# Feed-forward phase: the transpose of the quantised hidden activations moves from TensorE, PSUM and ScalarE to DMA transposes on the SP queue, and SP's load/store schedule is reordered around it

A Trainium2 kernel in raw Bass, reviewed for correctness before it was run.

## The reference

~~~python
import numpy as np
import jax
import jax.numpy as jnp
def _softmax(x, axis=-1):
    return jax.nn.softmax(x, axis=axis)
def _gelu(x):
    return jax.nn.gelu(x, approximate=True)
def _silu(x):
    return jax.nn.silu(x)
def _sigmoid(x):
    return jax.nn.sigmoid(x)
def _layernorm(x, axis=-1, eps=1e-05):
    m = jnp.mean(x, axis=axis, keepdims=True)
    v = jnp.var(x, axis=axis, keepdims=True)
    return (x - m) / jnp.sqrt(v + eps)
def _scatter_add(tgt, idx, src, axis=0):
    return tgt.at[idx].add(src)
def _segment_sum(src, seg, n):
    return jax.ops.segment_sum(src, seg, n)
kernel_name = 'mk_xattn_ffn_d1_seqx_r4_1746db'
def setup_inputs(seed: int=0):
    np.random.seed(seed)
    _w = jnp.asarray
    def _rec_inputs():
        import jax
        import jax.numpy as jnp
        _rk = jax.random.key(seed)
        x = -0.0003929 + 0.9999 * jax.random.normal(jax.random.fold_in(_rk, 1), (16, 100, 512), jnp.float32)
        _lenS = 100 - jax.random.randint(jax.random.fold_in(_rk, 7), (16,), 0, max(1, 100 // 4) + 1, jnp.int32)
        _lenS2 = 361 - jax.random.randint(jax.random.fold_in(_rk, 8), (16,), 0, max(1, 361 // 4) + 1, jnp.int32)
        _ctx_1024P = jax.random.normal(jax.random.fold_in(_rk, 11), (16, 16, 256), jnp.float32)
        _ctx_1024c = jax.random.dirichlet(jax.random.fold_in(_rk, 511), 0.3 * jnp.ones((16,), jnp.float32), (16, 361))
        _ctx_1024t = jnp.einsum('bsk,bkd->bsd', _ctx_1024c, _ctx_1024P)
        _ctx_1024t = _ctx_1024t * jax.lax.rsqrt(jnp.mean(jnp.square(_ctx_1024t)) + 1e-12) * 0.953939
        ctx_1024 = 0.000227908 + 0.99994 * (_ctx_1024t + 0.3 * jax.random.normal(jax.random.fold_in(_rk, 611), (16, 361, 256), jnp.float32))
        return (x, ctx_1024)
    x, ctx_1024 = _rec_inputs()
    def _L0_xattn_setup():
        import jax, jax.numpy as jnp
        import numpy as np
        EPS = 1e-05
        def rmsnorm(x, g, eps=EPS):
            var = jnp.mean(jnp.square(x), axis=-1, keepdims=True)
            return x * jax.lax.rsqrt(var + eps) * g
        key = jax.random.key(seed)
        ks = jax.random.split(key, 8)
        B, Sq, Skv = (2, 1024, 128)
        dim, cdim, H, D = (512, 256, 16, 128)
        inner = H * D
        s = lambda f: 1.0 / np.sqrt(f)
        return {'hidden_states': jax.random.normal(ks[0], (B, Sq, dim), jnp.float32), 'encoder_hidden_states': jax.random.normal(ks[1], (B, Skv, cdim), jnp.float32), 'Wq': jax.random.normal(ks[2], (dim, inner), jnp.float32) * s(dim), 'Wk': jax.random.normal(ks[3], (cdim, inner), jnp.float32) * s(cdim), 'Wv': jax.random.normal(ks[4], (cdim, inner), jnp.float32) * s(cdim), 'Wo': jax.random.normal(ks[5], (inner, dim), jnp.float32) * s(inner), 'gq': jnp.ones((D,), jnp.float32), 'gk': jnp.ones((D,), jnp.float32)}
    _L0_xattn_all = _L0_xattn_setup()
    _L0_xattn_in = {k: v for k, v in _L0_xattn_all.items() if k in ('Wq', 'Wk', 'Wv', 'Wo', 'gq', 'gk')}
    del _L0_xattn_all
    def _L0_ffn_setup():
        import jax, jax.numpy as jnp
        import numpy as np
        EPS = 1e-05
        def fwht(x):
            orig_shape = x.shape
            n = orig_shape[-1]
            x = x.reshape(-1, n)
            h = 1
            while h < n:
                x = x.reshape(-1, n // (2 * h), 2, h)
                a, b = (x[:, :, 0, :], x[:, :, 1, :])
                x = jnp.stack([a + b, a - b], axis=2).reshape(-1, n)
                h *= 2
            return (x * (1.0 / np.sqrt(n))).reshape(orig_shape)
        def act_quant(x):
            scale = 127.0 / jnp.clip(jnp.max(jnp.abs(x), axis=-1, keepdims=True), EPS)
            q = jnp.clip(jnp.round(x * scale), -128.0, 127.0) / scale
            return x + jax.lax.stop_gradient(q - x)
        def weight_quant(w):
            scale = jnp.clip(jnp.mean(jnp.abs(w)), EPS)
            q = jnp.clip(jnp.round(w / scale), -1.0, 1.0) * scale
            return w + jax.lax.stop_gradient(q - w)
        def h_bitlinear(x, w):
            xq = act_quant(fwht(x))
            wq = weight_quant(w)
            return jnp.einsum('bsh,oh->bso', xq, wq)
        key = jax.random.key(seed)
        k1, k2, k3, k4 = jax.random.split(key, 4)
        H, I = (512, 2048)
        B, S = (2, 512)
        hidden_states = jax.random.normal(k1, (B, S, H), dtype=jnp.float32)
        w_gate = jax.random.normal(k2, (I, H), dtype=jnp.float32) * 0.02
        w_up = jax.random.normal(k3, (I, H), dtype=jnp.float32) * 0.02
        w_down = jax.random.normal(k4, (H, I), dtype=jnp.float32) * 0.02
        return {'hidden_states': hidden_states, 'w_gate': w_gate, 'w_up': w_up, 'w_down': w_down}
    _L0_ffn_all = _L0_ffn_setup()
    _L0_ffn_in = {k: v for k, v in _L0_ffn_all.items() if k in ('w_gate', 'w_up', 'w_down')}
    del _L0_ffn_all
    return {'x': x, 'ctx_1024': ctx_1024, 'L0_xattn_Wq': _L0_xattn_in['Wq'], 'L0_xattn_Wk': _L0_xattn_in['Wk'], 'L0_xattn_Wv': _L0_xattn_in['Wv'], 'L0_xattn_Wo': _L0_xattn_in['Wo'], 'L0_xattn_gq': _L0_xattn_in['gq'], 'L0_xattn_gk': _L0_xattn_in['gk'], 'L0_ffn_w_gate': _L0_ffn_in['w_gate'], 'L0_ffn_w_up': _L0_ffn_in['w_up'], 'L0_ffn_w_down': _L0_ffn_in['w_down']}
def reference(x, ctx_1024, L0_xattn_Wq, L0_xattn_Wk, L0_xattn_Wv, L0_xattn_Wo, L0_xattn_gq, L0_xattn_gk, L0_ffn_w_gate, L0_ffn_w_up, L0_ffn_w_down):
    import jax
    import jax.numpy as jnp
    def _L0_xattn_ref(hidden_states, encoder_hidden_states, Wq, Wk, Wv, Wo, gq, gk):
        import jax, jax.numpy as jnp
        import numpy as np
        EPS = 1e-05
        def rmsnorm(x, g, eps=EPS):
            var = jnp.mean(jnp.square(x), axis=-1, keepdims=True)
            return x * jax.lax.rsqrt(var + eps) * g
        B, Sq, _ = hidden_states.shape
        Skv = encoder_hidden_states.shape[1]
        D = gq.shape[0]
        H = Wq.shape[1] // D
        scale = 1.0 / np.sqrt(D)
        q = (hidden_states @ Wq).reshape(B, Sq, H, D)
        k = (encoder_hidden_states @ Wk).reshape(B, Skv, H, D)
        v = (encoder_hidden_states @ Wv).reshape(B, Skv, H, D)
        q = rmsnorm(q, gq)
        k = rmsnorm(k, gk)
        scores = jnp.einsum('bqhd,bkhd->bhqk', q, k) * scale
        attn = jax.nn.softmax(scores, axis=-1)
        out = jnp.einsum('bhqk,bkhd->bqhd', attn, v)
        out = out.reshape(B, Sq, H * D)
        return out @ Wo
    def _L0_ffn_ref(hidden_states, w_gate, w_up, w_down):
        import jax, jax.numpy as jnp
        import numpy as np
        EPS = 1e-05
        def fwht(x):
            orig_shape = x.shape
            n = orig_shape[-1]
            x = x.reshape(-1, n)
            h = 1
            while h < n:
                x = x.reshape(-1, n // (2 * h), 2, h)
                a, b = (x[:, :, 0, :], x[:, :, 1, :])
                x = jnp.stack([a + b, a - b], axis=2).reshape(-1, n)
                h *= 2
            return (x * (1.0 / np.sqrt(n))).reshape(orig_shape)
        def act_quant(x):
            scale = 127.0 / jnp.clip(jnp.max(jnp.abs(x), axis=-1, keepdims=True), EPS)
            q = jnp.clip(jnp.round(x * scale), -128.0, 127.0) / scale
            return x + jax.lax.stop_gradient(q - x)
        def weight_quant(w):
            scale = jnp.clip(jnp.mean(jnp.abs(w)), EPS)
            q = jnp.clip(jnp.round(w / scale), -1.0, 1.0) * scale
            return w + jax.lax.stop_gradient(q - w)
        def h_bitlinear(x, w):
            xq = act_quant(fwht(x))
            wq = weight_quant(w)
            return jnp.einsum('bsh,oh->bso', xq, wq)
        gate = h_bitlinear(hidden_states, w_gate)
        up = h_bitlinear(hidden_states, w_up)
        return h_bitlinear(jax.nn.silu(gate) * up, w_down)
    x = x + _L0_xattn_ref(_layernorm(x, axis=-1), ctx_1024, L0_xattn_Wq, L0_xattn_Wk, L0_xattn_Wv, L0_xattn_Wo, L0_xattn_gq, L0_xattn_gk)
    x = x + _L0_ffn_ref(_layernorm(x, axis=-1), L0_ffn_w_gate, L0_ffn_w_up, L0_ffn_w_down)
    return x
_drawn_inputs = setup_inputs
def setup_inputs(seed=0):
    import zlib
    import numpy as np
    out = dict(_drawn_inputs(seed))
    spreads = {'L0_xattn_gq': (1.0, 0.2), 'L0_xattn_gk': (1.0, 0.2)}
    factors = {}
    for name, (base, spread) in spreads.items():
        noise = np.random.default_rng([zlib.crc32(name.encode()), seed]).standard_normal(out[name].shape)
        drawn = base * np.exp(spread * noise) if base else spread * noise
        out[name] = jnp.asarray(drawn.astype(out[name].dtype))
    for name, factor in factors.items():
        out[name] = (out[name] * factor).astype(out[name].dtype)
    return out
~~~

## The kernel before

This version passed the check below.

Parts that the change does not touch are left out, as marked.

~~~python
import concourse.bass as bass
from concourse import mybir
from contextlib import ExitStack
F32 = mybir.dt.float32
F32R = mybir.dt.float32r
BF16 = mybir.dt.bfloat16
FP8 = mybir.dt.float8e4
ALU = mybir.AluOpType
ACT = mybir.ActivationFunctionType
AX = mybir.AxisListType
P = 128
B, SQ, DIM = 16, 100, 512
SK, CD = 361, 256
H, D = 16, 128
INNER = H * D
FF = 2048
T = B * SQ
EPS = 1e-5
SKR = 19
SKP = SK + 1
DC, CC, FC = DIM // P, CD // P, FF // P
HG = 4
NG = H // HG
KW = [121, 120, 120]
KO = [0, 121, 241]
QS = 4
GB = 4
GT = GB * SQ
G = B // GB
LAST_B = B - 1
MAGIC = 1.5 * 2.0 ** 23
WC = 4
HB, HC = 256, 2
NB = FF // DIM
TT = P
TILES = -(-T // TT)
LAST_TOK = T - TT
def build(nc, x, ctxT, ctx_k, wq, wk, wv, wo, gq, gk, w_ff, ident_in, had_in, out):
    q_dram = nc.dram_tensor("q_dram", [B, D, H, SQ], F32, kind="Internal").ap()
    rk_dram = nc.dram_tensor("rk_dram", [2, HG * SK], F32, kind="Internal").ap()
    o_dram = nc.dram_tensor("o_dram", [H, D, T], F32, kind="Internal").ap()
    wt_dram = nc.dram_tensor("wt_dram", [3 * WC, P, FF // 2], BF16, kind="Internal").ap()
    with ExitStack() as top:
        def sbt(ctx, name, shape, dt=F32):
            return ctx.enter_context(nc.sbuf_tensor(name, shape, dt))
        def sem(name):
            return top.enter_context(nc.semaphore(name))
# ... lines 48 to 88 left out
def queries(nc, sbt, sem, passed, weights, ident, rq_all, neg_half, asums, d_q, x, wq, wk, wv, gq, gk, w_ff, ctxT,
# ... lines 90 to 92 left out
    QW = HG * D
    KWD = INNER // 2
    with ExitStack() as ctx:
# ... lines 96 to 112 left out
        psQ = [ctx.enter_context(nc.psum_tensor(f"psQ{i}", [P, 512], F32)) for i in range(2)]
        psX = [ctx.enter_context(nc.psum_tensor(f"psX{c}", [P, 512], F32)) for c in range(DC)]
        psS = ctx.enter_context(nc.psum_tensor("psS1", [P, 512], F32))
        psR = ctx.enter_context(nc.psum_tensor("psR", [P, GB, H], F32))
# ... lines 117 to 138 left out
        SPLIT_AT = {0: 1, 2: 2, 4: 3, 8: 4, 10: 5}
        sp_passed, pe_passed, dve_passed = (passed[e] for e in ("sp", "pe", "dve"))
        LOAD_AT = {0: 0, 3: 1, 7: 2, 10: 3}
        SUM_AT = {4: 0, 5: 1, 7: 2, 8: 3, 10: 4, 11: 5, 13: 6, 14: 7}
# ... lines 143 to 223 left out
        def _(pe):
            pe.wait_ge(d_id, 16)
            pe.wait_ge(g_const, 3)
            def transposes(g):
                if due(g * DC):
                    pe.wait_ge(v_xlo, g * DC)
                for b in range(GB):
                    pe.wait_ge(v_xn, g * GB + b + 1)
                    for c in range(DC):
                        last = nc.tensor.transpose(psX[c][:, b * SQ:(b + 1) * SQ], xn[:, b, c * P:(c + 1) * P], ident[0:SQ, 0:SQ])
                    last.then_inc(p_xT, 1)
            def squares(g, h):
                pe.wait_ge(g_sqlo, g * H + h + 1)
# ... lines 237 to 289 left out
        def _(act):
# ... lines 291 to 293 left out
            def split(i):
                act.wait_ge(d_st[i % 2], 16 * (i // 2 + 1))
                nc.scalar.activation(pieces[i][1], staged(i), ACT.Copy).then_inc(a_whi, 1)
            def split_first(k):
                act.wait_ge(d_st[0], 16)
                nc.scalar.activation(pieces[0][1][:, :, halves[k]], staged(0)[:, :, halves[k]], ACT.Copy).then_inc((a_first, a_whi)[k], 1)
            def sum_ff(g, i):
                c, k = i // 2, i % 2
# ... lines 302 to 309 left out
            def high_xT(g):
                act.wait_ge(p_xT, g * GB + GB)
                for c in range(DC):
                    if c < DC - 1:
                        if due((g - 1) * (DC - 1) + c + 1):
                            act.wait_ge(p_read, (g - 1) * (DC - 1) + c + 1)
                    else:
                        if due(g * H):
                            act.wait_ge(p_q, g * H)
                    nc.scalar.activation(xT_hi[:, c, :], psX[c][:, 0:GT], ACT.Copy).then_inc(a_xhi, 1)
            def group(g, first, last):
                for h in range(H):
# ... lines 322 to 341 left out
            act.wait_ge(d_c, 16)
            nc.scalar.activation(cT_hi[:, 0, :, 0:SK], cT_in[:], ACT.Copy).then_inc(a_c, 1)
        @block.vector
        def _(dve):
# ... lines 346 to 357 left out
            def statistics(g, batches):
                for b in batches:
                    dve.wait_ge(d_x[b], (g + 1) * 16)
                    nc.vector.bn_stats(st[:, b, :], x_in[:, b, :]).then_inc(v_stat, 1)
                for b in batches:
# ... lines 363 to 368 left out
            def norm(g, batches):
                dve.wait_ge(g_rstd, g + 1)
                for b in batches:
                    if due((g - 1) * GB + b + 1):
                        dve.wait_ge(p_xT, (g - 1) * GB + b + 1)
                    nc.vector.tensor_scalar(xn[:, b, :], x_in[:, b, :], mv[:, b, 0:1], rstd[:, b:b + 1],
                                            ALU.subtract, ALU.mult).then_inc(v_xn, 1)
# ... lines 376 to 431 left out
def attention(nc, sbt, sem, passed, weights, ident, rq_all, neg_half, asums, w127, d_stored, d_o, d_first, ctxT, ctx_k, w_ff,
              q_dram, rk_dram, o_dram, o_in, wt_dram, wo, d_wo, wo_first):
    wk_hi, wk_lo, wv_sb, sel = (weights[k] for k in ("wk_hi", "wk_lo", "wv", "sel"))
    UQ = HG * SQ
    LEAD = 11
    HEADS, UNITS = B * H, B * NG
    CHUNKS = 3 * WC * FF // DIM
    with ExitStack() as ctx:
# ... lines 440 to 464 left out
        psK = [ctx.enter_context(nc.psum_tensor(f"psK{i}", [P, 512], F32)) for i in range(2)]
        psN = ctx.enter_context(nc.psum_tensor("psN", [P, 512], F32))
        psS = ctx.enter_context(nc.psum_tensor("psS2", [P, 512], F32))
        psP = ctx.enter_context(nc.psum_tensor("psP", [P, 512], F32))
        psZ = [ctx.enter_context(nc.psum_tensor(f"psZ{i}", [P, 512], F32)) for i in range(CC)]
        psV = ctx.enter_context(nc.psum_tensor("psV", [P, 512], F32))
# ... lines 471 to 483 left out
        WO_AT = {(UNITS - 2 + i // HG, i % HG): i for i in range(H // 2)}
# ... lines 485 to 510 left out
        def _(sp):
            def load_q(u, b, j):
                src = q_dram[bass.ds(held(sp, b), 1), :, j * HG:(j + 1) * HG, :].rearrange("a d h q -> d (a h) q")
                if due(held(sp, u - 1)):
                    sp.wait_ge(v_q, held(sp, u - 1))
                sp.dma_start(q_in[:, j % 2, :].rearrange("p (h q) -> p h q", q=SQ), src).then_inc(d_q[j % 2], 16)
            def load_cT(b):
# ... lines 518 to 542 left out
            def store_o(u, b, j):
                tok = held(sp, b * SQ)
                dst = o_dram[j * HG:(j + 1) * HG, :, bass.ds(tok, SQ)].rearrange("h d t -> d h t")
                sp.wait_ge(a_o, held(sp, u + 1))
                apart(sp, sp_passed)
                sp.dma_start(dst, o[:, j % 2, :].rearrange("p (h q) -> p h q", q=SQ)).then_inc(d_o[j % 2], 16)
            def unit(u, b, j, par):
                if j == 0 and real(b, B - 1):
# ... lines 551 to 556 left out
                if isinstance(u, int) and u == UNITS - 4:
                    for i in range(2):
                        sp.wait_ge(d_o[i], 16 * NG)
                    sp.dma_start(o_in[:], o_dram[:, :, 0:TT].rearrange("h d t -> d h t")).then_inc(d_first, 16)
                if real(u + 2, UNITS):
                    load_q(u + 2, b + (j + 2) // NG, (j + 2) % NG)
# ... lines 563 to 577 left out
            def store_w(k, piece, j):
                cols = slice(j * DIM // 2, (j + 1) * DIM // 2)
                dst = wt_dram[bass.ds(held(sp, piece), 1), :, cols].rearrange("a p n -> p (a n)")
                sp.wait_ge(v_wt, held(sp, k + 1))
                apart(sp, sp_passed)
                sp.dma_start(dst, w_out[:, j % 2, :].bitcast(BF16)).then_inc(d_wt[j % 2], 16)
# ... lines 584 to 623 left out
        def _(pe):
# ... lines 625 to 644 left out
            def scores(n, u, j, h):
                if h == 0:
                    pe.wait_ge(v_q, u + 1)
                pe.wait_ge(v_klo, n + 1)
                if due(n):
# ... lines 650 to 665 left out
            def gather(u, j, slot, c):
                pe.wait_ge(v_pT, u * HG + HG)
                if due(u):
                    pe.wait_ge(v_z if c else a_z, u)
                n = 0
                for i in range(3):
# ... lines 672 to 689 left out
            def unit(u, b, j, par):
                for h in range(HG):
# ... lines 692 to 708 left out
                    if h >= 2 and real(u - 1, UNITS):
                        if j == 1 and h == 2:
                            pe.wait_ge(v_cK, b + 1)
                        gather(u - 1, (j - 1) % NG, par if j else 1 - par, h - 2)
            nc.tensor.matmul(psV[:, 0:3], ones[:], asums[:], start=True, stop=True).then_inc(p_sum, 1)
            pipeline(pe, unit)
        @block.scalar
        def _(act):
            def high_cT(b, slot):
                act.wait_ge(d_cT, b * 16)
                if due(b * H - H):
                    act.wait_ge(p_k, b * H - H)
                nc.scalar.activation(cT_hi[:, slot, :, 0:SK], cT_in[:], ACT.Copy).then_inc(a_cT, 1)
            def high_cK(b, slot):
                if due(b * 48):
# ... lines 724 to 726 left out
                for i in range(3):
                    nc.scalar.activation(cK_hi[0:KW[i], slot, i, :], cK_in[0:KW[i], i, :], ACT.Copy).then_inc(a_cK, 1)
            def high_q(u, count, j):
                act.wait_ge(d_q[j % 2], count)
                if due(u * HG - HG):
                    act.wait_ge(p_s, u * HG - HG)
                nc.scalar.activation(q_hi[:, j % 2, :], q_in[:, j % 2, :], ACT.Copy).then_inc(a_q, 1)
            def high_k(m, j, h):
                act.wait_ge(p_k, m + 1)
# ... lines 736 to 754 left out
            def high_pT(n, u, j, h):
# ... lines 756 to 759 left out
                nc.scalar.activation(pT_hi[0:KW[0], j % 2, :, h * SQ:(h + 1) * SQ],
                                     psP[0:KW[0], 0:3 * SQ].rearrange("p (i q) -> p i q", q=SQ),
                                     ACT.Copy).then_inc(a_pT, 1)
            def copy_z(u):
                act.wait_ge(p_z, u * CC + 1)
                if due(u):
                    act.wait_ge(p_v, u)
                nc.scalar.activation(z[:, 0, :], psZ[0][:, 0:UQ], ACT.Copy).then_inc(a_z, 1)
            def copy_o(u, count, j):
                act.wait_ge(p_v, u + 1)
                if due(count):
                    act.wait_ge(d_o[j % 2], count)
                nc.scalar.activation(o[:, j % 2, :], psV[:, 0:UQ], ACT.Copy).then_inc(a_o, 1)
            def load_w(k, piece, j):
                piece = piece if isinstance(piece, int) else act.snap(piece)
# ... lines 775 to 809 left out
        def _(dve):
# ... lines 811 to 846 left out
            def low_q(u, b, j):
                dve.wait_ge(a_q, u + 1)
                nc.vector.tensor_tensor(q_lo[:, j % 2, :], q_in[:, j % 2, :], q_hi[:, j % 2, :].bitcast(F32),
                                        ALU.subtract).then_inc(v_q, 1)
                nc.vector.tensor_copy(rq[:, j % 2, :], rq_all[:, bass.ds(b, 1), j * HG:(j + 1) * HG]
                                      .rearrange("p a h -> p (a h)")).then_inc(v_rq, 1)
# ... lines 853 to 933 left out
def feed_forward(nc, sbt, sem, passed, ident, neg_half, w127, o_in, d_stored, d_first, x, wo, d_wo, wo_first, had_in, o_dram,
                 wt_dram, out):
    HF = FF // 2
    with ExitStack() as ctx:
        sb = lambda name, shape, dt=F32: sbt(ctx, name, shape, dt)
        s = sem
        HALF = H // 2
# ... lines 941 to 952 left out
        mag1, mag2 = sb("mag1", [P, DIM]), sb("mag2", [P, FF])
        q1, q1T = sb("q1", [P, DIM], BF16), sb("q1T", [P, DC, TT], BF16)
        q2, q2T = sb("q2", [P, FF], BF16), sb("q2T", [P, FC, TT], BF16)
        sil = sb("sil", [P, 2, DIM])
        hid = stage[:, 0, :].rearrange("p (n j) -> p n j", j=DIM)
        half_rot = stage[:, 1, :].rearrange("p (n j) -> p n j", j=DIM)
        hT_hi, hT_lo = sb("hT_hi", [P, FC, TT], F32R), sb("hT_lo", [P, FC, TT], F32R)
        y = sb("y", [P, DIM])
        ident_b = sb("ident_b", [P, P], BF16)
        warm = sb("warm3", [P, 1])
        psB = ctx.enter_context(nc.psum_tensor("psB", [P, NB, DIM], F32))
        psA = ctx.enter_context(nc.psum_tensor("psA", [P, DIM], F32))
        psF = ctx.enter_context(nc.psum_tensor("psF", [P, DIM], F32))
        psT = [ctx.enter_context(nc.psum_tensor(f"psT{i}", [P, DIM], F32)) for i in range(2)]
        psTb = [t[:].bitcast(BF16) for t in psT]
        d_o, d_x, d_out = s("d3_o"), s("d3_x"), s("d3_out")
        a_w, v_w, d_had, v_had, d_wt, v_ident, g_zero = s("a3_w"), s("v3_w"), s("d3_had"), s("v3_had"), s("d3_wt"), s("v3_ident"), s("g3_zero")
        a_o, v_o, g_o = s("a3_o"), s("v3_o"), s("g3_o")
        p_out, p_xT, p_rx, p_q1T, p_gu, p_hT, p_rh, p_q2T, p_down = (
            s(f"p3_{n}") for n in ("out", "xT", "rx", "q1T", "gu", "hT", "rh", "q2T", "down"))
        v_x1, v_st, v_ag, v_ve, g_rs, v_xn, v_xr = (s(n) for n in ("v3_x1", "v3_st", "v3_ag", "v3_ve", "g3_rs", "v3_xn", "v3_xr"))
        a_xT, v_xT = s("a3_xT"), s("v3_xT")
        v_mx4 = s("v3_mx4")
        v_scale = [s(f"v3_scale{i}") for i in range(2)]
        a_mag, v_q = ([s(f"{n}{i}") for i in range(2)] for n in ("a3_mag", "v3_q"))
        a_q1T, a_q2T, a_sil, v_h, g_pair0, v_pair1, v_r2, g_r2 = (s(n) for n in ("a3_q1T", "a3_q2T", "a3_sil", "v3_h", "g3_pair0", "v3_pair1",
                                                                                  "v3_r2", "g3_r2"))
        a_hT, v_hT, a_y, g_y, g_old = s("a3_hT"), s("v3_hT"), s("a3_y"), s("g3_y"), s("g3_old")
        PIECES = HALF // 2
        wo_v = wo.rearrange("(j h d) n -> j d h n", d=D, h=2)
        slots = [place[:, k * HF:(k + 1) * HF] for place in (stage[:, 0, :], mag2) for k in range(2)]
        NO, OH = 4, H // 4
        AHEAD = 6
        pool_passed, pe_passed, dve_passed = (passed[e] for e in ("pool", "pe", "dve"))
        block = ctx.enter_context(nc.Block())
        def real(t):
            return not isinstance(t, int) or 0 <= t < TILES
        def pipeline(eng, step, reach):
            step(-2)
            step(-1)
            with eng.Fori(0, TILES - reach) as i:
                step(i)
            for i in range(TILES - reach, TILES):
                step(i)
        @block.sync
        def _(sp):
            def load_o(t, tok):
                src = o_dram[:, :, bass.ds(tok, TT)].rearrange("h d t -> d h t")
                sp.wait_ge(v_o, NO + min(t, 2) - 1 if isinstance(t, int) else NO + 1)
                if due(t - 2):
                    sp.wait_ge(g_o, t - 2)
                sp.dma_start(o_in[:], src).then_inc(d_o, 16)
            def load_x(t, tok):
                src = x[bass.ds(tok, TT), :]
                sp.wait_ge(v_x1, t)
                sp.dma_start(x_in[:], src).then_inc(d_x, 16)
            def load(t, tok):
                load_o(t, tok)
                load_x(t, tok)
            def store(t, tok):
                dst = out[bass.ds(tok, TT), :]
                sp.wait_ge(g_y, t + 1 if isinstance(t, int) else sp.snap(t + 1))
                sp.dma_start(dst, y[:]).then_inc(d_out, 16)
            for i in range(PIECES):
                sp.dma_start(slots[i].rearrange("p (h n) -> p h n", h=2), wo_v[PIECES + i]).then_inc(d_wo[i], 16)
            sp.dma_start(x_in[:], x[0:TT, :]).then_inc(d_x, 16)
            sp.dma_start(stage[:, 1, 0:HC * HB].rearrange("p (c n) -> p c n", c=HC), had_in.rearrange("(c p) n -> p c n", p=P)
                         ).then_inc(d_had, 16)
            for i in range(2):
                sp.wait_ge(d_stored[i], 16 * B * NG // 2)
            load_o(1, TT)
            for w in range(3):
                sp.dma_start(wt[:, w, :, :].bitcast(BF16), wt_dram[w * WC:(w + 1) * WC].rearrange("c p n -> p c n")
                             ).then_inc(d_wt, 16)
            load_x(1, TT)
            for t in range(2, 4):
                load(t, t * TT)
            with sp.Fori(4, TILES - 1) as t:
                load(sp.snap(t), sp.snap(t * TT))
                store(t - 4, sp.snap((t - 4) * TT))
            load(TILES - 1, LAST_TOK)
            for t in range(TILES - 5, TILES):
                store(t, min(t * TT, LAST_TOK))
            sp.wait_ge(d_out, 16 * TILES)
        @block.gpsimd
        def _(pool):
            nc.gpsimd.memset(x1[:], 0.0).then_inc(g_zero, 1)
            pool.wait_ge(g_zero, 1)
            def inverse_deviation(t):
                pool.wait_ge(v_ve, t + 1)
                nc.gpsimd.tensor_tensor(rstd[:], ve[:], neg_half[:], op=ALU.pow).then_inc(g_rs, 1)
            def low_o(t):
                pool.wait_ge(a_o, t + NO)
                pool.wait_ge(v_xr, 2 * t)
                nc.gpsimd.tensor_tensor(o_lo[:], o_in[:], o_hi[:].bitcast(F32), op=ALU.subtract).then_inc(g_o, 1)
            def move_residuals(t):
                if due(t + 1):
                    pool.wait_ge(g_y, t + 1)
                pool.wait_ge(v_x1, min(t + 3, TILES) if isinstance(t, int) else t + 3)
                apart(pool, pool_passed)
                nc.gpsimd.tensor_copy(x1[:, 0, :], x1[:, 1, :]).then_inc(g_old, 1)
# ... lines 1054 to 1056 left out
            def rotate_pair0(t):
                pool.wait_ge(v_h, t * NB + 2)
                if due(t * NB):
                    pool.wait_ge(p_hT, t * NB)
                src, dst = (r[:, 0:2, :].rearrange("p n (k j) -> p n k j", j=HB) for r in (hid, half_rot))
                for k, op in enumerate((ALU.add, ALU.subtract)):
                    nc.gpsimd.tensor_tensor(dst[:, :, k, :], src[:, :, 0, :], src[:, :, 1, :], op=op).then_inc(g_pair0, 1)
                pool.wait_ge(g_pair0, t * NB + 2)
                for b, op in enumerate((ALU.add, ALU.subtract)):
                    nc.gpsimd.tensor_tensor(hid[:, b, :], half_rot[:, 0, :], half_rot[:, 1, :], op=op).then_inc(g_pair0, 1)
            def rotate_across(t):
                pool.wait_ge(v_pair1, t * 6 + 6)
                pool.wait_ge(g_pair0, t * NB + NB)
                nc.gpsimd.tensor_tensor(half_rot[:, 2:4, :], hid[:, 0:2, :], hid[:, 2:4, :], op=ALU.subtract).then_inc(g_r2, 1)
            def result(t):
                pool.wait_ge(a_y, t + 1)
                pool.wait_ge(g_old, (t + 2) * 2)
                nc.gpsimd.tensor_tensor(y[:], y[:], x1[:, 0, :], op=ALU.add).then_inc(g_y, 1)
            def step(i):
                if real(i + 1):
                    rotate_pair0(i + 1)
# ... lines 1078 to 1087 left out
        def _(pe):
            def out_proj(t, heads):
# ... lines 1090 to 1105 left out
                if heads[-1] == H - 1:
                    last.then_inc(p_out, 1)
            def norm_T(t):
                pe.wait_ge(v_xr, t * 2 + 2)
                for c in range(DC):
                    last = nc.tensor.transpose(psA[:, c * P:(c + 1) * P], xr[:, c * P:(c + 1) * P], ident[:])
                last.then_inc(p_xT, 1)
            def rotate_in(t):
                pe.wait_ge(v_xT, t + 1)
# ... lines 1115 to 1120 left out
                for k in range(DIM // HB):
                    for c in range(HC):
                        for m in (xT_hi, xT_lo):
                            last = nc.tensor.matmul(psF[:, k * HB:(k + 1) * HB], m[:, k * HC + c, :], had[:, c, :],
                                                    start=(c == 0 and m is xT_hi), stop=(c == HC - 1 and m is xT_lo))
                last.then_inc(p_rx, 1)
            def q1_T(t):
                pe.wait_ge(v_q[0], t + 1)
                if due(t * NB):
                    pe.wait_ge(v_hT, t * NB)
                for c in range(DC):
                    last = nc.tensor.transpose(psTb[1][:, c * P:(c + 1) * P], q1[:, c * P:(c + 1) * P], ident_b[:])
                last.then_inc(p_q1T, 1)
            def gate_up(t, j):
                if j == 0:
                    pe.wait_ge(a_q1T, t + 1)
                    if isinstance(t, int) and t == 0:
                        pe.wait_ge(d_wt, 48)
                if j < 2 and due(2 * t - 1 + j):
                    pe.wait_ge(a_mag[1], 2 * t - 1 + j)
                if due(t * NB + j - 1):
                    pe.wait_ge(v_h, t * NB + j - 1)
                apart(pe, pe_passed)
                for k in range(2):
                    for c in range(DC):
                        last = nc.tensor.matmul(psB[:, 2 * (j % 2) + k, :], q1T[:, c, :],
                                                wt[:, k, c, j * DIM:(j + 1) * DIM], start=(c == 0), stop=(c == DC - 1))
                last.then_inc(p_gu, 1)
            def hidden_T(t, n):
                if n % 2 == 0:
                    pe.wait_ge(g_r2 if n else v_r2, t + 1)
                if n < 2:
                    if due(t * 2):
                        pe.wait_ge(a_q2T, t * 2)
                    pe.wait_ge(a_q1T, t + 1)
                else:
                    pe.wait_ge(v_hT, t * NB + n - 1)
                for c in range(DC):
                    last = nc.tensor.transpose(psT[n % 2][:, c * P:(c + 1) * P], half_rot[:, n, c * P:(c + 1) * P], ident[:])
                last.then_inc(p_hT, 1)
            def rotate_hidden(t, n):
                pe.wait_ge(v_hT, t * NB + n + 1)
                if n == 0:
                    pe.wait_ge(v_h, t * NB + NB)
                for k in range(DIM // HB):
                    for c in range(HC):
                        for m in (hT_hi, hT_lo):
                            last = nc.tensor.matmul(psB[:, n, k * HB:(k + 1) * HB], m[:, n * DC + k * HC + c, :], had[:, c, :],
                                                    start=(c == 0 and m is hT_hi), stop=(c == HC - 1 and m is hT_lo))
                last.then_inc(p_rh, 1)
            def q2_T(t, k, quantised):
                pe.wait_ge(v_hT, t * NB + NB)
                if k == 1:
                    pe.wait_ge(a_q1T, quantised)
                pe.wait_ge(v_q[1], 2 * t + k + 1)
                for c in range(FC // 2):
                    i = k * FC // 2 + c
                    last = nc.tensor.transpose(psTb[k][:, c * P:(c + 1) * P], q2[:, i * P:(i + 1) * P], ident_b[:])
                last.then_inc(p_q2T, 1)
            def down(t, k, rotated):
                if k == 0:
                    pe.wait_ge(a_mag[0], rotated)
                pe.wait_ge(a_q2T, 2 * t + k + 1)
                apart(pe, pe_passed)
                for i in range(k * FC // 2, (k + 1) * FC // 2):
                    last = nc.tensor.matmul(psF[:], q2T[:, i, :], wt[:, 2, i // WC, (i % WC) * DIM:(i % WC + 1) * DIM],
                                            start=(i == 0), stop=(i == FC - 1))
                if k == 1:
                    last.then_inc(p_down, 1)
            def step(i):
                front = i + 2 if not isinstance(i, int) else min(i + 2, TILES)
                for j in range(NB):
                    if real(i + 1):
                        gate_up(i + 1, j)
                    if j < 2 and real(i):
                        q2_T(i, j, front)
                if real(i + 2):
                    out_proj(i + 2, range(AHEAD, H))
                if real(i + 1):
                    hidden_T(i + 1, 0)
                    hidden_T(i + 1, 1)
                if real(i):
                    down(i, 0, front)
                    down(i, 1, front)
                if real(i + 1):
                    rotate_hidden(i + 1, 0)
                    hidden_T(i + 1, 2)
                    rotate_hidden(i + 1, 1)
                    hidden_T(i + 1, 3)
                if real(i + 2):
                    norm_T(i + 2)
# ... lines 1212 to 1226 left out
        def _(act):
            def high_o(t):
                act.wait_ge(d_o, t * 16)
                act.wait_ge(v_o, NO + min(t, 2) - 1 if isinstance(t, int) else NO + 1)
                act.wait_ge(p_out, t)
                nc.scalar.activation(o_hi[:], o_in[:], ACT.Copy).then_inc(a_o, 1)
            def high_hT(t, n):
                act.wait_ge(p_hT, t * NB + n + 1)
                if n == 0:
                    if due(t * NB):
                        act.wait_ge(p_rh, t * NB)
                nc.scalar.activation(hT_hi[:, n * DC:(n + 1) * DC, :].rearrange("p c t -> p (c t)"),
                                     psT[n % 2][:], ACT.Copy).then_inc(a_hT, 1)
            def high_xT(t):
                act.wait_ge(p_xT, t + 1)
                if due(t):
                    act.wait_ge(p_rx, t)
                nc.scalar.activation(xT_hi[:].rearrange("p c t -> p (c t)"), psA[:], ACT.Copy).then_inc(a_xT, 1)
            def round1(t):
                act.wait_ge(v_scale[0], 5 * t + 4)
                if due(t):
                    act.wait_ge(v_q[0], t)
                nc.scalar.activation(mag1[:], psF[:], ACT.Copy, bias=MAGIC, scale=sq[:, 0:1]).then_inc(a_mag[0], 1)
            def round2(t, k):
                if k == 0:
                    act.wait_ge(v_scale[1], 5 * t + 4)
                    act.wait_ge(v_q[1], 2 * t)
                nc.scalar.activation(mag2[:, k * HF:(k + 1) * HF],
                                     psB[:, k * NB // 2:(k + 1) * NB // 2, :].rearrange("p n j -> p (n j)"), ACT.Copy,
                                     bias=MAGIC, scale=sq[:, 1:2]).then_inc(a_mag[1], 1)
            def copy_q2T(t, k):
                act.wait_ge(p_q2T, 2 * t + k + 1)
                if k == 0:
                    act.wait_ge(p_down, t)
                nc.scalar.activation(q2T[:, k * FC // 2:(k + 1) * FC // 2, :].rearrange("p c t -> p (c t)"),
                                     psTb[k][:, 0:FC // 2 * TT], ACT.Copy).then_inc(a_q2T, 1)
            def copy_q1T(t):
                act.wait_ge(p_q1T, t + 1)
                if due(t * NB):
                    act.wait_ge(p_gu, t * NB)
                nc.scalar.activation(q1T[:].rearrange("p c t -> p (c t)"), psTb[1][:, 0:DIM], ACT.Copy).then_inc(a_q1T, 1)
            def scale_down(t):
                act.wait_ge(p_down, t + 1)
                act.wait_ge(d_out, t * 16)
                act.wait_ge(v_scale[1], 5 * t + 5)
                nc.scalar.activation(y[:], psF[:], ACT.Copy, scale=ald[:]).then_inc(a_y, 1)
            def silus(t, blocks):
                act.wait_ge(v_scale[0], 5 * t + 5)
                for j in blocks:
                    act.wait_ge(p_gu, t * NB + j + 1)
                    if due(t * NB + j - 1):
                        act.wait_ge(v_h, t * NB + j - 1)
                    nc.scalar.activation(sil[:, j % 2, :], psB[:, 2 * (j % 2), :], ACT.Silu, scale=al[:, 0:1]
                                         ).then_inc(a_sil, 1)
            def step(i):
                if isinstance(i, int) and i == -2:
                    high_o(1)
                for j in range(NB):
                    if real(i + 1):
                        silus(i + 1, (j,))
                    if j < 2 and real(i):
                        copy_q2T(i, j)
                if real(i + 1):
                    high_hT(i + 1, 0)
                    high_hT(i + 1, 1)
                if real(i + 3) and not (isinstance(i, int) and i == -2):
                    high_o(i + 3)
                if real(i):
                    scale_down(i)
                if real(i + 1):
                    high_hT(i + 1, 2)
                    high_hT(i + 1, 3)
                if real(i + 2):
                    high_xT(i + 2)
                if real(i + 2):
                    round1(i + 2)
                if real(i + 1):
# ... lines 1304 to 1313 left out
            for k in range(NO):
                heads = slice(k * OH, (k + 1) * OH)
                nc.scalar.activation(o_hi[:, heads, :], o_in[:, heads, :], ACT.Copy).then_inc(a_o, 1)
            for i in range(PIECES):
                high_wo(i)
# ... lines 1319 to 1321 left out
        def _(dve):
            nc.vector.tensor_copy(ident_b[:], ident[:]).then_inc(v_ident, 1)
            for k in range(NO):
                heads = slice(k * OH, (k + 1) * OH)
# ... lines 1326 to 1337 left out
            def low_hT(t, n):
                dve.wait_ge(a_hT, t * NB + n + 1)
                nc.vector.tensor_tensor(hT_lo[:, n * DC:(n + 1) * DC, :].rearrange("p c t -> p (c t)"), psT[n % 2][:],
                                        hT_hi[:, n * DC:(n + 1) * DC, :].rearrange("p c t -> p (c t)").bitcast(F32),
                                        ALU.subtract).then_inc(v_hT, 1)
            def residual(t):
                dve.wait_ge(p_out, t + 1)
                dve.wait_ge(d_x, t * 16 + 16)
                dve.wait_ge(g_zero, 1)
                if due(t * 2):
# ... lines 1348 to 1363 left out
            def rotate_halves(t):
                dve.wait_ge(v_xn, t + 1)
                if due(t):
                    dve.wait_ge(p_xT, t)
                for k, op in enumerate((ALU.add, ALU.subtract)):
                    nc.vector.tensor_tensor(xr[:, k * HB:(k + 1) * HB], xn[:, 0:HB], xn[:, HB:], op).then_inc(v_xr, 1)
# ... lines 1370 to 1386 left out
            def peak(t, n):
                dve.wait_ge(p_rh, t * NB + n + 1)
                if due(5 * t - 4):
                    dve.wait_ge(v_scale[1], 5 * t - 4)
                nc.vector.tensor_reduce(mx4[:, n:n + 1], psB[:, n, :], axis=AX.X, op=ALU.max,
                                        apply_absolute_value=True).then_inc(v_mx4, 1)
            def scales1(t):
                dve.wait_ge(p_rx, t + 1)
                if due(t * NB):
                    dve.wait_ge(a_sil, t * NB)
                if due(t * NB):
                    dve.wait_ge(v_h, t * NB)
                scales(0, t, psF[:], DIM, al[:], w127[:, 0:2])
            def scales2(t):
                dve.wait_ge(v_mx4, t * NB + NB)
                dve.wait_ge(a_y, t)
                scales(1, t, mx4[:], FF, ald[:], w127[:, 2:3])
            def to_int(q, mag, count):
                nc.vector.tensor_scalar(q, mag, MAGIC, 127.0, ALU.subtract, ALU.min).then_inc(count, 1)
            def ints1(t):
                dve.wait_ge(a_mag[0], t + 1)
                if due(t):
                    dve.wait_ge(p_q1T, t)
                to_int(q1[:], mag1[:], v_q[0])
            def ints2(t):
                for k in range(2):
                    dve.wait_ge(a_mag[1], 2 * t + k + 1)
                    dve.wait_ge(p_q2T, 2 * t)
                    to_int(q2[:, k * HF:(k + 1) * HF], mag2[:, k * HF:(k + 1) * HF], v_q[1])
            def hidden(t, j):
                dve.wait_ge(a_sil, t * NB + j + 1)
                if j == 0:
                    if due(t):
                        dve.wait_ge(v_r2, t)
                    if due(t):
                        dve.wait_ge(g_r2, t)
                nc.vector.scalar_tensor_tensor(hid[:, j, :], psB[:, 2 * (j % 2) + 1, :], al[:, 1:2], sil[:, j % 2, :],
                                               ALU.mult, ALU.mult).then_inc(v_h, 1)
            def rotate_within(t, n):
                dve.wait_ge(v_h, t * NB + n + 1)
                if due(t * NB):
                    dve.wait_ge(p_hT, t * NB)
                for k, op in enumerate((ALU.add, ALU.subtract)):
                    nc.vector.tensor_tensor(half_rot[:, n, k * HB:(k + 1) * HB], hid[:, n, 0:HB], hid[:, n, HB:], op
                                            ).then_inc(v_pair1, 1)
            def rotate_pair1(t):
                dve.wait_ge(v_pair1, t * 6 + 4)
                for b, op in enumerate((ALU.add, ALU.subtract)):
                    nc.vector.tensor_tensor(hid[:, 2 + b, :], half_rot[:, 2, :], half_rot[:, 3, :], op).then_inc(v_pair1, 1)
            def rotate_across(t):
                dve.wait_ge(v_pair1, t * 6 + 6)
                dve.wait_ge(g_pair0, t * NB + NB)
                nc.vector.tensor_tensor(half_rot[:, 0:2, :], hid[:, 0:2, :], hid[:, 2:4, :], ALU.add).then_inc(v_r2, 1)
            def step(i):
                if real(i + 1):
                    for n in range(3):
# ... lines 1443 to 1478 left out
def kernel(x, ctx_1024, L0_xattn_Wq, L0_xattn_Wk, L0_xattn_Wv, L0_xattn_Wo, L0_xattn_gq, L0_xattn_gk,
# ... lines 1480 to 1498 left out
    args = [nc.dram_tensor(k, a.shape, F32, kind="ExternalInput").ap() for k, a in arrays.items()]
    out = nc.dram_tensor("out", [T, DIM], F32, kind="ExternalOutput").ap()
# ... lines 1501 to 1504 left out
~~~

## The change

The quantised hidden block `q2` has to be turned so that its features lie on partitions before the down projection. The new version lets the DMA crossbar write `q2T` directly from `q2`, in two halves per tile. This frees TensorE of sixteen transposes per tile, ScalarE of two PSUM copies, and the `psT` banks of one user. SP becomes a per-tile `step` that turns `q2`, prefetches `x` and `o`, and stores the result. The down projection starts on the first half as soon as that half has arrived.

~~~diff
--- before.py
+++ after.py
@@ -964,19 +964,19 @@
         psA = ctx.enter_context(nc.psum_tensor("psA", [P, DIM], F32))
         psF = ctx.enter_context(nc.psum_tensor("psF", [P, DIM], F32))
         psT = [ctx.enter_context(nc.psum_tensor(f"psT{i}", [P, DIM], F32)) for i in range(2)]
         psTb = [t[:].bitcast(BF16) for t in psT]
-        d_o, d_x, d_out = s("d3_o"), s("d3_x"), s("d3_out")
+        d_o, d_x, d_out, d_q2T = s("d3_o"), s("d3_x"), s("d3_out"), s("d3_q2T")
         a_w, v_w, d_had, v_had, d_wt, v_ident, g_zero = s("a3_w"), s("v3_w"), s("d3_had"), s("v3_had"), s("d3_wt"), s("v3_ident"), s("g3_zero")
         a_o, v_o, g_o = s("a3_o"), s("v3_o"), s("g3_o")
-        p_out, p_xT, p_rx, p_q1T, p_gu, p_hT, p_rh, p_q2T, p_down = (
-            s(f"p3_{n}") for n in ("out", "xT", "rx", "q1T", "gu", "hT", "rh", "q2T", "down"))
+        p_out, p_xT, p_rx, p_q1T, p_gu, p_hT, p_rh, p_down = (
+            s(f"p3_{n}") for n in ("out", "xT", "rx", "q1T", "gu", "hT", "rh", "down"))
         v_x1, v_st, v_ag, v_ve, g_rs, v_xn, v_xr = (s(n) for n in ("v3_x1", "v3_st", "v3_ag", "v3_ve", "g3_rs", "v3_xn", "v3_xr"))
         a_xT, v_xT = s("a3_xT"), s("v3_xT")
         v_mx4 = s("v3_mx4")
         v_scale = [s(f"v3_scale{i}") for i in range(2)]
         a_mag, v_q = ([s(f"{n}{i}") for i in range(2)] for n in ("a3_mag", "v3_q"))
-        a_q1T, a_q2T, a_sil, v_h, g_pair0, v_pair1, v_r2, g_r2 = (s(n) for n in ("a3_q1T", "a3_q2T", "a3_sil", "v3_h", "g3_pair0", "v3_pair1",
+        a_q1T, a_sil, v_h, g_pair0, v_pair1, v_r2, g_r2 = (s(n) for n in ("a3_q1T", "a3_sil", "v3_h", "g3_pair0", "v3_pair1",
                                                                                   "v3_r2", "g3_r2"))
         a_hT, v_hT, a_y, g_y, g_old = s("a3_hT"), s("v3_hT"), s("a3_y"), s("g3_y"), s("g3_old")
         PIECES = HALF // 2
         wo_v = wo.rearrange("(j h d) n -> j d h n", d=D, h=2)
@@ -1005,11 +1005,17 @@
             def load_x(t, tok):
                 src = x[bass.ds(tok, TT), :]
                 sp.wait_ge(v_x1, t)
                 sp.dma_start(x_in[:], src).then_inc(d_x, 16)
-            def load(t, tok):
-                load_o(t, tok)
-                load_x(t, tok)
+            def start(t):
+                return min(t * TT, LAST_TOK) if isinstance(t, int) else t * TT
+            def turn_q2(t):
+                if due(t):
+                    sp.wait_ge(p_down, held(sp, t))
+                for k in range(2):
+                    sp.wait_ge(v_q[1], held(sp, t * 2 + (k + 1)))
+                    sp.dma_start_transpose(q2T[:, k * FC // 2:(k + 1) * FC // 2, :],
+                                           q2[:, k * HF:(k + 1) * HF]).then_inc(d_q2T, 16)
             def store(t, tok):
                 dst = out[bass.ds(tok, TT), :]
                 sp.wait_ge(g_y, t + 1 if isinstance(t, int) else sp.snap(t + 1))
                 sp.dma_start(dst, y[:]).then_inc(d_out, 16)
@@ -1024,16 +1030,23 @@
             for w in range(3):
                 sp.dma_start(wt[:, w, :, :].bitcast(BF16), wt_dram[w * WC:(w + 1) * WC].rearrange("c p n -> p c n")
                              ).then_inc(d_wt, 16)
             load_x(1, TT)
-            for t in range(2, 4):
-                load(t, t * TT)
-            with sp.Fori(4, TILES - 1) as t:
-                load(sp.snap(t), sp.snap(t * TT))
-                store(t - 4, sp.snap((t - 4) * TT))
-            load(TILES - 1, LAST_TOK)
-            for t in range(TILES - 5, TILES):
-                store(t, min(t * TT, LAST_TOK))
+            load_o(2, 2 * TT)
+            load_x(2, 2 * TT)
+            load_o(3, 3 * TT)
+            def step(i):
+                turn_q2(i)
+                if real(i + 3):
+                    load_x(held(sp, i + 3), held(sp, start(i + 3)))
+                if real(i + 4):
+                    load_o(held(sp, i + 4), held(sp, start(i + 4)))
+                store(i, held(sp, start(i)))
+            step(0)
+            with sp.Fori(1, TILES - 5) as i:
+                step(i)
+            for i in range(TILES - 5, TILES):
+                step(i)
             sp.wait_ge(d_out, 16 * TILES)
         @block.gpsimd
         def _(pool):
             nc.gpsimd.memset(x1[:], 0.0).then_inc(g_zero, 1)
@@ -1149,10 +1162,8 @@
             def hidden_T(t, n):
                 if n % 2 == 0:
                     pe.wait_ge(g_r2 if n else v_r2, t + 1)
                 if n < 2:
-                    if due(t * 2):
-                        pe.wait_ge(a_q2T, t * 2)
                     pe.wait_ge(a_q1T, t + 1)
                 else:
                     pe.wait_ge(v_hT, t * NB + n - 1)
                 for c in range(DC):
@@ -1167,21 +1178,12 @@
                         for m in (hT_hi, hT_lo):
                             last = nc.tensor.matmul(psB[:, n, k * HB:(k + 1) * HB], m[:, n * DC + k * HC + c, :], had[:, c, :],
                                                     start=(c == 0 and m is hT_hi), stop=(c == HC - 1 and m is hT_lo))
                 last.then_inc(p_rh, 1)
-            def q2_T(t, k, quantised):
-                pe.wait_ge(v_hT, t * NB + NB)
-                if k == 1:
-                    pe.wait_ge(a_q1T, quantised)
-                pe.wait_ge(v_q[1], 2 * t + k + 1)
-                for c in range(FC // 2):
-                    i = k * FC // 2 + c
-                    last = nc.tensor.transpose(psTb[k][:, c * P:(c + 1) * P], q2[:, i * P:(i + 1) * P], ident_b[:])
-                last.then_inc(p_q2T, 1)
             def down(t, k, rotated):
                 if k == 0:
                     pe.wait_ge(a_mag[0], rotated)
-                pe.wait_ge(a_q2T, 2 * t + k + 1)
+                pe.wait_ge(d_q2T, t * 32 + (k * 16 + 16))
                 apart(pe, pe_passed)
                 for i in range(k * FC // 2, (k + 1) * FC // 2):
                     last = nc.tensor.matmul(psF[:], q2T[:, i, :], wt[:, 2, i // WC, (i % WC) * DIM:(i % WC + 1) * DIM],
                                             start=(i == 0), stop=(i == FC - 1))
@@ -1191,10 +1193,8 @@
                 front = i + 2 if not isinstance(i, int) else min(i + 2, TILES)
                 for j in range(NB):
                     if real(i + 1):
                         gate_up(i + 1, j)
-                    if j < 2 and real(i):
-                        q2_T(i, j, front)
                 if real(i + 2):
                     out_proj(i + 2, range(AHEAD, H))
                 if real(i + 1):
                     hidden_T(i + 1, 0)
@@ -1253,14 +1253,8 @@
                     act.wait_ge(v_q[1], 2 * t)
                 nc.scalar.activation(mag2[:, k * HF:(k + 1) * HF],
                                      psB[:, k * NB // 2:(k + 1) * NB // 2, :].rearrange("p n j -> p (n j)"), ACT.Copy,
                                      bias=MAGIC, scale=sq[:, 1:2]).then_inc(a_mag[1], 1)
-            def copy_q2T(t, k):
-                act.wait_ge(p_q2T, 2 * t + k + 1)
-                if k == 0:
-                    act.wait_ge(p_down, t)
-                nc.scalar.activation(q2T[:, k * FC // 2:(k + 1) * FC // 2, :].rearrange("p c t -> p (c t)"),
-                                     psTb[k][:, 0:FC // 2 * TT], ACT.Copy).then_inc(a_q2T, 1)
             def copy_q1T(t):
                 act.wait_ge(p_q1T, t + 1)
                 if due(t * NB):
                     act.wait_ge(p_gu, t * NB)
@@ -1283,10 +1277,8 @@
                     high_o(1)
                 for j in range(NB):
                     if real(i + 1):
                         silus(i + 1, (j,))
-                    if j < 2 and real(i):
-                        copy_q2T(i, j)
                 if real(i + 1):
                     high_hT(i + 1, 0)
                     high_hT(i + 1, 1)
                 if real(i + 3) and not (isinstance(i, int) and i == -2):
@@ -1410,9 +1402,10 @@
                 to_int(q1[:], mag1[:], v_q[0])
             def ints2(t):
                 for k in range(2):
                     dve.wait_ge(a_mag[1], 2 * t + k + 1)
-                    dve.wait_ge(p_q2T, 2 * t)
+                    if due(t):
+                        dve.wait_ge(d_q2T, t * 32)
                     to_int(q2[:, k * HF:(k + 1) * HF], mag2[:, k * HF:(k + 1) * HF], v_q[1])
             def hidden(t, j):
                 dve.wait_ge(a_sil, t * NB + j + 1)
                 if j == 0:
~~~

## The check

The check is the build for the chip, then a run in the instruction-level simulator with its race detector on. The run must end, and the outputs must be finite and agree with the reference within bounds. The ways it can end:

A. it passes
B. a data race: two accesses to the same memory (SBUF, PSUM or DRAM) that nothing orders, a PSUM bank conflict among them
C. a semaphore race: a wait that different increments can meet, or an increment or clear that is not ordered with a wait and can change what the wait sees
D. deadlock or hang: instructions wait on each other for ever, whether the build finds the cycle, the simulator stops, or the run times out
E. NaN or inf turns up in an output or on the way
F. wrong values: finite, but they differ from the reference by more than the check allows
G. a read of memory that was never written or still holds another tile's data, or an access out of bounds
H. the build refuses the kernel: no space, an operand or instruction that the hardware rules do not allow, or a check of the builder such as low-precision accumulation
I. the chip stops the program with an error

## The review, before the run

**PSUM banks `psT`.** `hidden_T` loses its `a_q2T` wait. Its remaining wait `a_q1T >= t+1` implies `q1_T(t)`, which waited for `v_hT >= t*NB`. Every `low_hT` of tile t-1 is then done, and each of those waited for its `high_hT`. The `psTb[1]` read by `copy_q1T` is covered by the same `a_q1T`. Safe.

**`q2` reuse.** `ints2(t)` waits for `d_q2T >= t*32`, the full count of both transposes of every earlier tile. No transpose of tile t can be issued before `v_q[1]` reaches 2t+1, so this wait has one meaning. Safe.

**`q2T` reuse.** `turn_q2(t)` waits for `p_down >= t`, which the last matmul of `down(t-1, 1)` raises. PE runs in order, so both halves are free. Safe.

**SP trips.** TILES = 13.
- `step` runs for 0, then 1..7 in the loop, then 8..12, which gives 13 stores for `16 * TILES`.
- `x` loads are 0, 1, 2 and then 3..12. `o` loads are 1, 2, 3 and then 4..12.
- The largest tile loaded inside the loop is 11, at token 1408. Tile 12 is static and gets `LAST_TOK` = 1472.

**Deadlock.**
- `turn_q2(i)` needs tile i's integers and `down(i-1)`.
- `load_x(i+3)` needs `residual(i+2)`, whose `out_proj` stands before `down(i)` in PE's step.
- `load_o(i+4)` needs `low_o(i+3)`, which rests on `high_o(i+3)` and `rotate_halves(i+2)`.
- `store(i)` needs `result(i)`, and `scale_down(i+1)` needs that store.

No cycle is visible.

**Transpose legality.** The data is bf16 with 128 partitions, SBUF to SBUF, issued from SP, and only one stream transposes. That fits the Trainium skill's page "DMA: Bandwidth & Descriptors". Three things are not visible: the address alignment of `q2T`, the builder's acceptance of the `[P, 8, 128]` output, and the scope of `held`. Each leaves a small build risk.

**Numerics.** The integers stay within ±127 and are exact in bf16, so the values are unchanged if the layout is `out[p, c, t] = in[t, c*128+p]`.

**Least trusted place: `d_q2T` as PE reads it.** `turn_q2` issues two DMAs per tile, both with `.then_inc(d_q2T, 16)`. Between them stands only `sp.wait_ge(v_q[1], held(sp, t * 2 + (k + 1)))`. That wait is met by DVE's second `to_int`, which does not wait for the first transpose of tile t. Nothing stops both transposes being in flight together, and a 256 KiB transfer very likely outlasts the second conversion of 1024 elements.

PE then does `pe.wait_ge(d_q2T, t * 32 + (k * 16 + 16))`. For tile 0 and k=0 the threshold is 16. The DMA page explains that the sixteen counts come from engines finishing separately, and that completion is not FIFO even on one issuing engine. Ten counts of the first half plus six of the second reach 16 with the first half of `q2T` incomplete. `down(0, 0)` may then read chunks 0..7 before they land. The ambiguity recurs at 48, 80 and so on for every tile. Only the k=1 threshold, `t*32+32`, names a definite state.

The rest of the kernel avoids this pattern:
- `d_q[j % 2]`, `d_o[j % 2]`, `d_wt[j % 2]`, `d_st[i % 2]` and `d_wo[i]` keep separate semaphores for DMAs that may overlap.
- `d3_wt` carries three DMAs, but its only visible wait is for the total of 48.
- `d3_x`, `d3_o` and `d3_out` have one DMA in flight at a time.

A detector that follows happens-before should reject the intermediate wait as one that either DMA's increments can meet. The same hole could be reported as a data race on `q2T`. One semaphore per half, each waited at `16*(t+1)`, would close it.

Chances: A 15%, B 7%, C 65%, D 3%, E 1%, F 2%, G 1%, H 6%, I 0%.

Forecast: C

## The result

The version failed with a semaphore race.

~~~text
SemaphoreRace: PE (I-13666) waits for semaphore $208 d3_q2T >= 16, which can be met by SP (I-13039) (incremented it to 16) and also by SP (I-13041) (incremented it to 32): on hardware the wait may pass after either.
~~~

## The repair

A later version passed the same check. Against the failing version:

~~~diff
--- before.py
+++ after.py
@@ -959,37 +959,38 @@
         hT_hi, hT_lo = sb("hT_hi", [P, FC, TT], F32R), sb("hT_lo", [P, FC, TT], F32R)
         y = sb("y", [P, DIM])
         ident_b = sb("ident_b", [P, P], BF16)
         warm = sb("warm3", [P, 1])
         psB = ctx.enter_context(nc.psum_tensor("psB", [P, NB, DIM], F32))
         psA = ctx.enter_context(nc.psum_tensor("psA", [P, DIM], F32))
         psF = ctx.enter_context(nc.psum_tensor("psF", [P, DIM], F32))
         psT = [ctx.enter_context(nc.psum_tensor(f"psT{i}", [P, DIM], F32)) for i in range(2)]
         psTb = [t[:].bitcast(BF16) for t in psT]
-        d_o, d_x, d_out, d_q2T = s("d3_o"), s("d3_x"), s("d3_out"), s("d3_q2T")
+        d_o, d_x, d_out = s("d3_o"), s("d3_x"), s("d3_out")
+        d_q2T = [s("d3_q2T0"), s("d3_q2T1")]
         a_w, v_w, d_had, v_had, d_wt, v_ident, g_zero = s("a3_w"), s("v3_w"), s("d3_had"), s("v3_had"), s("d3_wt"), s("v3_ident"), s("g3_zero")
         a_o, v_o, g_o = s("a3_o"), s("v3_o"), s("g3_o")
         p_out, p_xT, p_rx, p_q1T, p_gu, p_hT, p_rh, p_down = (
             s(f"p3_{n}") for n in ("out", "xT", "rx", "q1T", "gu", "hT", "rh", "down"))
         v_x1, v_st, v_ag, v_ve, g_rs, v_xn, v_xr = (s(n) for n in ("v3_x1", "v3_st", "v3_ag", "v3_ve", "g3_rs", "v3_xn", "v3_xr"))
         a_xT, v_xT = s("a3_xT"), s("v3_xT")
         v_mx4 = s("v3_mx4")
         v_scale = [s(f"v3_scale{i}") for i in range(2)]
         a_mag, v_q = ([s(f"{n}{i}") for i in range(2)] for n in ("a3_mag", "v3_q"))
         a_q1T, a_sil, v_h, g_pair0, v_pair1, v_r2, g_r2 = (s(n) for n in ("a3_q1T", "a3_sil", "v3_h", "g3_pair0", "v3_pair1",
                                                                                   "v3_r2", "g3_r2"))
         a_hT, v_hT, a_y, g_y, g_old = s("a3_hT"), s("v3_hT"), s("a3_y"), s("g3_y"), s("g3_old")
         PIECES = HALF // 2
         wo_v = wo.rearrange("(j h d) n -> j d h n", d=D, h=2)
         slots = [place[:, k * HF:(k + 1) * HF] for place in (stage[:, 0, :], mag2) for k in range(2)]
         NO, OH = 4, H // 4
         AHEAD = 6
-        pool_passed, pe_passed, dve_passed = (passed[e] for e in ("pool", "pe", "dve"))
+        sp_passed, pool_passed, pe_passed, dve_passed = (passed[e] for e in ("sp", "pool", "pe", "dve"))
         block = ctx.enter_context(nc.Block())
         def real(t):
             return not isinstance(t, int) or 0 <= t < TILES
         def pipeline(eng, step, reach):
             step(-2)
             step(-1)
             with eng.Fori(0, TILES - reach) as i:
                 step(i)
             for i in range(TILES - reach, TILES):
@@ -1007,20 +1008,21 @@
                 sp.wait_ge(v_x1, t)
                 sp.dma_start(x_in[:], src).then_inc(d_x, 16)
             def start(t):
                 return min(t * TT, LAST_TOK) if isinstance(t, int) else t * TT
             def turn_q2(t):
                 if due(t):
                     sp.wait_ge(p_down, held(sp, t))
                 for k in range(2):
                     sp.wait_ge(v_q[1], held(sp, t * 2 + (k + 1)))
+                    apart(sp, sp_passed)
                     sp.dma_start_transpose(q2T[:, k * FC // 2:(k + 1) * FC // 2, :],
-                                           q2[:, k * HF:(k + 1) * HF]).then_inc(d_q2T, 16)
+                                           q2[:, k * HF:(k + 1) * HF]).then_inc(d_q2T[k], 16)
             def store(t, tok):
                 dst = out[bass.ds(tok, TT), :]
                 sp.wait_ge(g_y, t + 1 if isinstance(t, int) else sp.snap(t + 1))
                 sp.dma_start(dst, y[:]).then_inc(d_out, 16)
             for i in range(PIECES):
                 sp.dma_start(slots[i].rearrange("p (h n) -> p h n", h=2), wo_v[PIECES + i]).then_inc(d_wo[i], 16)
             sp.dma_start(x_in[:], x[0:TT, :]).then_inc(d_x, 16)
             sp.dma_start(stage[:, 1, 0:HC * HB].rearrange("p (c n) -> p c n", c=HC), had_in.rearrange("(c p) n -> p c n", p=P)
                          ).then_inc(d_had, 16)
@@ -1176,19 +1178,19 @@
                 for k in range(DIM // HB):
                     for c in range(HC):
                         for m in (hT_hi, hT_lo):
                             last = nc.tensor.matmul(psB[:, n, k * HB:(k + 1) * HB], m[:, n * DC + k * HC + c, :], had[:, c, :],
                                                     start=(c == 0 and m is hT_hi), stop=(c == HC - 1 and m is hT_lo))
                 last.then_inc(p_rh, 1)
             def down(t, k, rotated):
                 if k == 0:
                     pe.wait_ge(a_mag[0], rotated)
-                pe.wait_ge(d_q2T, t * 32 + (k * 16 + 16))
+                pe.wait_ge(d_q2T[k], t * 16 + 16)
                 apart(pe, pe_passed)
                 for i in range(k * FC // 2, (k + 1) * FC // 2):
                     last = nc.tensor.matmul(psF[:], q2T[:, i, :], wt[:, 2, i // WC, (i % WC) * DIM:(i % WC + 1) * DIM],
                                             start=(i == 0), stop=(i == FC - 1))
                 if k == 1:
                     last.then_inc(p_down, 1)
             def step(i):
                 front = i + 2 if not isinstance(i, int) else min(i + 2, TILES)
                 for j in range(NB):
@@ -1398,19 +1400,19 @@
             def ints1(t):
                 dve.wait_ge(a_mag[0], t + 1)
                 if due(t):
                     dve.wait_ge(p_q1T, t)
                 to_int(q1[:], mag1[:], v_q[0])
             def ints2(t):
                 for k in range(2):
                     dve.wait_ge(a_mag[1], 2 * t + k + 1)
                     if due(t):
-                        dve.wait_ge(d_q2T, t * 32)
+                        dve.wait_ge(d_q2T[k], t * 16)
                     to_int(q2[:, k * HF:(k + 1) * HF], mag2[:, k * HF:(k + 1) * HF], v_q[1])
             def hidden(t, j):
                 dve.wait_ge(a_sil, t * NB + j + 1)
                 if j == 0:
                     if due(t):
                         dve.wait_ge(v_r2, t)
                     if due(t):
                         dve.wait_ge(g_r2, t)
                 nc.vector.scalar_tensor_tensor(hid[:, j, :], psB[:, 2 * (j % 2) + 1, :], al[:, 1:2], sil[:, j % 2, :],
~~~

## Which parts matter

Each of these was run through the same check:

- only the part of the repair at lines 986 to 986 (from `pool_passed, pe_passed, dve_passed = (passed[e] for e in ("pool", "pe"`) of the failing version: failed with a semaphore race, as before

## Why

**The fault.** `turn_q2` issues two DMA transposes for each tile, and both end in `.then_inc(d_q2T, 16)` on one semaphore. PE reads that semaphore at half-tile steps: `pe.wait_ge(d_q2T, t * 32 + (k * 16 + 16))`. This works only if the first transpose's sixteen counts always arrive before any count of the second.

Nothing makes that so. Between the two DMAs SP passes only `sp.wait_ge(v_q[1], held(sp, t * 2 + (k + 1)))`. For k=1 that waits for DVE's second `to_int` of the tile. In `ints2(t)` DVE waits only for `a_mag[1]` and for `d_q2T >= t * 32`, the transposes of earlier tiles. Neither engine waits for the first transpose of tile t before the second is issued.

**The message.** The threshold `t * 32 + (k * 16 + 16)` equals 16 only for t=0 and k=0, so the reported wait is the one in `down(0, 0)`. In the order of issue, the first transpose of tile 0 takes the count from 0 to 16 and the second from 16 to 32. These are the two SP instructions named, "incremented it to 16" and "incremented it to 32". PE needs the first one's data, chunks 0 to 7 of `q2T`, but sixteen counts drawn from both transposes also satisfy the wait.

The same arithmetic gives ambiguous thresholds 48, 80 and so on for later tiles; the tool stopped at the first. The k=1 threshold `t * 32 + 32` is definite. It needs every count issued so far, and the next tile's first transpose waits for `p_down >= t + 1`, which `down(t, 1)` raises after its own wait.

**The repair.** Three changes belong together:
- `d_q2T` becomes a list of two semaphores.
- Each transpose increments `d_q2T[k]`.
- PE waits for `d_q2T[k]` at `t * 16 + 16`, and DVE for `d_q2T[k]` at `t * 16`.

Each semaphore now has one DMA in flight. The next transpose on `d_q2T[k]` comes after `p_down`, hence after PE has seen the full count of the current one. Every multiple of 16 therefore names one finished transpose. This is a cure and does not merely silence the check. PE can still start on the first half early. DVE's `t * 16` wait for half k is enough for reuse of that half of `q2`, because only transpose k reads it.

**The other lines.** The repair also binds `sp_passed` and calls `apart(sp, sp_passed)` before each transpose. The binding alone was run and failed with a semaphore race, as before. Without the call the name is unused in the new SP code, so that outcome is expected.

**Not settled.** The body of `apart` is among the lines left out, and no run has the semaphore split without the `apart` call. Whether that call is needed for a second complaint, or does nothing for the check, remains open. A smaller repair by reasoning is the split with its three users, without `apart` (not run). The failing run ended at the first race, so it says nothing of the values in `q2T`. The repaired version passed with the same transpose operands.

## On a chip

It could do harm on a chip, if PE reaches the wait while the first transpose is still in flight: `down(t, 0)` could multiply by parts of `q2T` that have not landed, giving wrong sums without an error. The Trainium skill's page "DMA: Bandwidth & Descriptors" says that engines post their counts separately and that two DMAs in flight on one semaphore let a wait pass early, with stale partitions observed on trn2. That observation was not made on this kernel, and the page does not say that those DMAs were transposes.

## The review in hindsight

The review named the fault, the letter and the place. The deciding step was to ask what stands between the two increments of one tile. It found only the `v_q[1]` wait, and checked that DVE's second `to_int` "does not wait for the first transpose of tile t". It then put numbers on the wait: threshold 16 for tile 0 and k=0, met by counts from both DMAs. The tool reported exactly that wait and that pair. Its proposed cure, one semaphore per half waited at `16*(t+1)`, is the split that the later version uses.

It separated the ambiguous thresholds from the definite ones: `t*32` in `ints2` and `t*32+32` in `down`. It also compared the new semaphore with `d_q[j % 2]` and `d_o[j % 2]`, which showed the convention that the change had left.

One step was weaker than it needed to be. The remark that a 256 KiB transfer "very likely outlasts the second conversion" is an estimate of time. The missing order already settles the matter, whichever finishes first. The review also did not discuss the absence of `apart` before the new DMAs, though `store_o` and `store_w` both call it; whether that matters is not shown.

## What to carry to other kernels

When one semaphore counts several DMAs, list every wait on it and ask which DMAs may be in flight when the wait is reached. Doubt a threshold unless it needs all the counts of every DMA that can have been issued before the wait passes, or the next DMA cannot be issued before the earlier one has been seen to land by its full count. When a PSUM copy is replaced by a DMA, a per-half count on one semaphore that was safe with in-order engine increments is no longer safe if the two DMAs can be in flight together. Give each DMA that may overlap another its own semaphore, unless every wait on a shared one is for the total of all of them.
